# Synchronisation of the modulation and gate matmuls with the loads of wmod in the first body of the adaLN block

A Trainium2 kernel in raw Bass, reviewed for correctness before it was run.

## The reference

~~~python
import numpy as np
import jax
import jax.numpy as jnp
def _softmax(x, axis=-1):
    return jax.nn.softmax(x, axis=axis)
def _gelu(x):
    return jax.nn.gelu(x, approximate=True)
def _silu(x):
    return jax.nn.silu(x)
def _sigmoid(x):
    return jax.nn.sigmoid(x)
def _layernorm(x, axis=-1, eps=1e-05):
    m = jnp.mean(x, axis=axis, keepdims=True)
    v = jnp.var(x, axis=axis, keepdims=True)
    return (x - m) / jnp.sqrt(v + eps)
def _scatter_add(tgt, idx, src, axis=0):
    return tgt.at[idx].add(src)
def _segment_sum(src, seg, n):
    return jax.ops.segment_sum(src, seg, n)
kernel_name = 'mk_adaln_d1_jaxref_r8_e26deb'
def setup_inputs(seed: int=0):
    np.random.seed(seed)
    _w = jnp.asarray
    def _L0_attn_setup():
        import jax, jax.numpy as jnp
        import numpy as np
        DIM = 256
        HEADS = 16
        HEAD_DIM = DIM // HEADS
        KVC = 64
        QC = 128
        B, S = (2, 256)
        ROPE_BASE = 10000.0
        def apply_rope(x):
            b, s, h, d = x.shape
            half = d // 2
            inv_freq = 1.0 / ROPE_BASE ** (jnp.arange(0, d, 2, dtype=jnp.float32) / d)
            ang = jnp.arange(s, dtype=jnp.float32)[:, None] * inv_freq[None, :]
            cos = jnp.cos(ang)[None, :, None, :].astype(x.dtype)
            sin = jnp.sin(ang)[None, :, None, :].astype(x.dtype)
            xs = x.reshape(b, s, h, half, 2)
            x0, x1 = (xs[..., 0], xs[..., 1])
            r0 = x0 * cos - x1 * sin
            r1 = x1 * cos + x0 * sin
            return jnp.stack([r0, r1], axis=-1).reshape(b, s, h, d)
        key = jax.random.key(seed)
        ks = jax.random.split(key, 9)
        def w(k, shape):
            fan_in = shape[0]
            return jax.random.normal(k, shape, dtype=jnp.float32) / np.sqrt(fan_in)
        return {'x': jax.random.normal(ks[0], (B, S, DIM), dtype=jnp.float32), 'w_kv_down': w(ks[1], (DIM, KVC)), 'w_kv_up_k': w(ks[2], (KVC, HEADS * HEAD_DIM)), 'w_kv_up_v': w(ks[3], (KVC, HEADS * HEAD_DIM)), 'w_q_down': w(ks[4], (DIM, QC)), 'w_q_up': w(ks[5], (QC, HEADS * HEAD_DIM)), 'w_k_rope': w(ks[6], (DIM, HEAD_DIM)), 'w_q_rope': w(ks[7], (DIM, HEAD_DIM)), 'w_out': w(ks[8], (HEADS * HEAD_DIM, DIM))}
    _L0_attn_in = _L0_attn_setup()
    def _L0_ffn_setup():
        import jax, jax.numpy as jnp
        import numpy as np
        B, S, D, H = (4, 256, 256, 1024)
        def fwht(x):
            orig_shape = x.shape
            n = orig_shape[-1]
            x = x.reshape(-1, n)
            h = 1
            while h < n:
                xb = x.reshape(-1, n // (2 * h), 2, h)
                a = xb[:, :, 0, :]
                b = xb[:, :, 1, :]
                x = jnp.stack([a + b, a - b], axis=2).reshape(-1, n)
                h *= 2
            scale = jnp.asarray(1.0 / np.sqrt(n), dtype=x.dtype)
            return (x * scale).reshape(orig_shape)
        key = jax.random.key(seed)
        kx, k1, k2, k3 = jax.random.split(key, 4)
        x = jax.random.normal(kx, (B, S, D), dtype=jnp.float32)
        W1 = jax.random.normal(k1, (H, D), dtype=jnp.float32) * (1.0 / np.sqrt(D))
        W2 = jax.random.normal(k2, (D, H), dtype=jnp.float32) * (1.0 / np.sqrt(H))
        W3 = jax.random.normal(k3, (H, D), dtype=jnp.float32) * (1.0 / np.sqrt(D))
        return {'x': x, 'W1': W1, 'W2': W2, 'W3': W3}
    _L0_ffn_in = _L0_ffn_setup()
    _L0_c = _w((lambda *s: np.random.randn(*s).astype(np.float32) * 0.05)(8, 256))
    _L0_wmod = _w((lambda *s: np.random.randn(*s).astype(np.float32) * 0.05)(256, 6 * 256) * 256 ** (-0.5))
    _d = {'L0_attn_x': _L0_attn_in['x'], 'L0_attn_w_kv_down': _L0_attn_in['w_kv_down'], 'L0_attn_w_kv_up_k': _L0_attn_in['w_kv_up_k'], 'L0_attn_w_kv_up_v': _L0_attn_in['w_kv_up_v'], 'L0_attn_w_q_down': _L0_attn_in['w_q_down'], 'L0_attn_w_q_up': _L0_attn_in['w_q_up'], 'L0_attn_w_k_rope': _L0_attn_in['w_k_rope'], 'L0_attn_w_q_rope': _L0_attn_in['w_q_rope'], 'L0_attn_w_out': _L0_attn_in['w_out'], 'L0_ffn_W1': _L0_ffn_in['W1'], 'L0_ffn_W2': _L0_ffn_in['W2'], 'L0_ffn_W3': _L0_ffn_in['W3'], 'L0_c': _L0_c, 'L0_wmod': _L0_wmod}
    _x0 = _d['L0_attn_x']
    _d['L0_attn_x'] = jax.random.normal(jax.random.fold_in(jax.random.key(seed), 1), (8, 512, 256), dtype=_x0.dtype)
    del _x0
    return _d
def reference(L0_attn_x, L0_attn_w_kv_down, L0_attn_w_kv_up_k, L0_attn_w_kv_up_v, L0_attn_w_q_down, L0_attn_w_q_up, L0_attn_w_k_rope, L0_attn_w_q_rope, L0_attn_w_out, L0_ffn_W1, L0_ffn_W2, L0_ffn_W3, L0_c, L0_wmod):
    def _L0_attn_ref(x, w_kv_down, w_kv_up_k, w_kv_up_v, w_q_down, w_q_up, w_k_rope, w_q_rope, w_out):
        import jax, jax.numpy as jnp
        import numpy as np
        DIM = 256
        HEADS = 16
        HEAD_DIM = DIM // HEADS
        KVC = 64
        QC = 128
        B, S = (2, 256)
        ROPE_BASE = 10000.0
        def apply_rope(x):
            b, s, h, d = x.shape
            half = d // 2
            inv_freq = 1.0 / ROPE_BASE ** (jnp.arange(0, d, 2, dtype=jnp.float32) / d)
            ang = jnp.arange(s, dtype=jnp.float32)[:, None] * inv_freq[None, :]
            cos = jnp.cos(ang)[None, :, None, :].astype(x.dtype)
            sin = jnp.sin(ang)[None, :, None, :].astype(x.dtype)
            xs = x.reshape(b, s, h, half, 2)
            x0, x1 = (xs[..., 0], xs[..., 1])
            r0 = x0 * cos - x1 * sin
            r1 = x1 * cos + x0 * sin
            return jnp.stack([r0, r1], axis=-1).reshape(b, s, h, d)
        b, s, _ = x.shape
        kv_latent = x @ w_kv_down
        k_c = (kv_latent @ w_kv_up_k).reshape(b, s, HEADS, HEAD_DIM)
        v_c = (kv_latent @ w_kv_up_v).reshape(b, s, HEADS, HEAD_DIM)
        k_r = jnp.broadcast_to((x @ w_k_rope)[:, :, None, :], (b, s, HEADS, HEAD_DIM))
        k_r = apply_rope(k_r)
        k = jnp.concatenate([k_c, k_r], axis=-1)
        q_c = (x @ w_q_down @ w_q_up).reshape(b, s, HEADS, HEAD_DIM)
        q_r = jnp.broadcast_to((x @ w_q_rope)[:, :, None, :], (b, s, HEADS, HEAD_DIM))
        q_r = apply_rope(q_r)
        q = jnp.concatenate([q_c, q_r], axis=-1)
        scale = 1.0 / np.sqrt(2 * HEAD_DIM)
        scores = jnp.einsum('bqhd,bkhd->bhqk', q, k) * scale
        attn = jax.nn.softmax(scores, axis=-1)
        out = jnp.einsum('bhqk,bkhd->bqhd', attn, v_c).reshape(b, s, HEADS * HEAD_DIM)
        return out @ w_out
    def _L0_ffn_ref(x, W1, W2, W3):
        import jax, jax.numpy as jnp
        import numpy as np
        B, S, D, H = (4, 256, 256, 1024)
        def fwht(x):
            orig_shape = x.shape
            n = orig_shape[-1]
            x = x.reshape(-1, n)
            h = 1
            while h < n:
                xb = x.reshape(-1, n // (2 * h), 2, h)
                a = xb[:, :, 0, :]
                b = xb[:, :, 1, :]
                x = jnp.stack([a + b, a - b], axis=2).reshape(-1, n)
                h *= 2
            scale = jnp.asarray(1.0 / np.sqrt(n), dtype=x.dtype)
            return (x * scale).reshape(orig_shape)
        up_gate = jnp.einsum('bsd,hd->bsh', x, W1)
        up_lin = jnp.einsum('bsd,hd->bsh', x, W3)
        hidden = jax.nn.silu(up_gate) * up_lin
        hidden = fwht(hidden)
        out = jnp.einsum('bsh,dh->bsd', hidden, W2)
        return out
    x = L0_attn_x
    mod = (_silu(L0_c) @ L0_wmod).reshape(L0_c.shape[0], 6, 1, -1)
    sa, ca, ga, sb, cb, gb = (mod[:, 0], mod[:, 1], mod[:, 2], mod[:, 3], mod[:, 4], mod[:, 5])
    ga = (2 * (ga >= 0) - 1) * jnp.maximum(jnp.abs(ga), 0.25)
    gb = (2 * (gb >= 0) - 1) * jnp.maximum(jnp.abs(gb), 0.25)
    h = _layernorm(x, axis=-1) * (1 + ca) + sa
    x = x + ga * _L0_attn_ref(h, L0_attn_w_kv_down, L0_attn_w_kv_up_k, L0_attn_w_kv_up_v, L0_attn_w_q_down, L0_attn_w_q_up, L0_attn_w_k_rope, L0_attn_w_q_rope, L0_attn_w_out)
    h = _layernorm(x, axis=-1) * (1 + cb) + sb
    x = x + gb * _L0_ffn_ref(h, L0_ffn_W1, L0_ffn_W2, L0_ffn_W3)
    return x
_drawn_inputs = setup_inputs
def setup_inputs(seed=0):
    import zlib
    import numpy as np
    out = dict(_drawn_inputs(seed))
    spreads = {}
    factors = {'L0_attn_w_k_rope': 4.194, 'L0_attn_w_q_rope': 4.242}
    for name, (base, spread) in spreads.items():
        noise = np.random.default_rng([zlib.crc32(name.encode()), seed]).standard_normal(out[name].shape)
        drawn = base * np.exp(spread * noise) if base else spread * noise
        out[name] = jnp.asarray(drawn.astype(out[name].dtype))
    for name, factor in factors.items():
        out[name] = (out[name] * factor).astype(out[name].dtype)
    return out
~~~

## The kernel before

This version failed with a data race:

~~~text
RaceCondition: Single-core race (core 0)
READ(wmod_sb) without proper synchronization with prior op WRITE(wmod_sb) that updates wmod_b to 16, but this READ only waited on wmod_b >= 0. The prior op is SDMA packets on HWDGE queue of SP (qSPDynamicHW) engines 0,1,2,3,4,5,6,7,8,9,10,11,12,13,14,15 (#6 on engine 0).
Prior Instruction I-58 :  SP DMACopy out=[dt.float32@wmod_sb_set+512:[[4096, 128], [2048, 2], [1, 1024]]] in=[dt.float32@wmod_set+512:[[1536, 128], [196608, 2], [1, 1024]]] queue=qSPDynamicHW mode=Copy oob_is_err=True cce_op=AluOpType.bypass single_packet=False ant_dge_precooked=True  update:S[wmod_b]+=16
Current Instruction I-534 :  PE Matmult out=[dt.float32@ps_set+2048:[[4096, 8], [1, 256]]] in=[dt.float32@wmod_sb_set+512:[[4096, 128], [1, 256]], dt.float32@silu_ct_set:[[16, 128], [1, 8]]] start_tensor_calc=True stop_tensor_calc=False tile_size=(128, 32) tile_position=(0, 0) 
~~~

Parts that the change does not touch are left out, as marked.

~~~python
import concourse.bass as bass
from concourse import mybir
from contextlib import ExitStack
def adaln_block(nc, x_in, first_in, wmod, wq_in, wb_in, w1t, w3t, w2t, trig_in, hada_in, out):
    f32 = mybir.dt.float32
    f32r = mybir.dt.float32r
    ALU = mybir.AluOpType
    ACT = mybir.ActivationFunctionType
    AX = mybir.AxisListType
    P = 128
    B, S, D = x_in.shape
    TT = S // P
    DT = D // P
    HD = trig_in.shape[0] // 4
    HEADS = D // HD
    LAT = P - trig_in.shape[0]
    HID = w1t.shape[1]
    HT = HID // P
    J = 4
    NG = HEADS // J
    STEPS = NG * TT
    LEAD = 6
    PART = 2 * HD
    MROW = 3 * PART
    SCALE = float(1.0 / (2 * HD) ** 0.5)
    EPS = 1e-5
    TILES = J * STEPS
    STACK_DMAS = 3 + 6
    LOADED = 16 * STACK_DMAS
    FW = HT * D // S
    MAXB, SCB, PVB, MISC = 0, 3, 6, 7
    GB, UB, OB = 0, 2, 4
    ctx = ExitStack()
    sem = lambda name: ctx.enter_context(nc.semaphore(name))
    sb = lambda name, shape, dt=f32: ctx.enter_context(nc.sbuf_tensor(name, shape, dt))
    flat = lambda t: t.rearrange("p a s -> p (a s)")
    with ctx:
        ps = ctx.enter_context(nc.psum_tensor("ps", [P, 8, 512], f32))
        inv_dram = nc.dram_tensor("inv_dram", (2 * J, S), f32, kind="Internal").ap()
        gates_dram = nc.dram_tensor("gates_dram", (B, 2 * D), f32, kind="Internal").ap()
# ... lines 41 to 51 left out
        Q_LO, Q_HI, K_HI, K_LO = range(4)
# ... lines 53 to 61 left out
        QS = J * S // P
# ... lines 63 to 73 left out
        def layer(*tensors):
            with ExitStack() as region:
                return [region.enter_context(nc.sbuf_tensor(*tensor)) for tensor in tensors]
# ... lines 77 to 86 left out
        _, wmod_sb, wq_raw, wb_raw, _, hid_lo = layer(
            ("places_0_to_2", [P, (NG - 1) * J * 2 * S], f32), ("wmod_sb", [P, DT, 6 * D + 2 * D], f32),
            ("wq_raw", [P, 2 * D], f32), ("wb_raw", [P, 4 * D], f32), ("rest_of_probs", [P, 2 * J * S - 6 * D], f32),
            ("hid_lo", [P, HT, S], f32r))
        first_in_sb, wmod_a, wmod_b, w_in, trig_in_sb = (sem(n) for n in ("first_in_sb", "wmod_a", "wmod_b", "w_in", "trig_in_sb"))
        x_first, x_second, x_rest = sem("x_first"), sem("x_second"), sem("x_rest")
        silu_c = sem("silu_c")
# ... lines 94 to 123 left out
        TASKS = [
# ... lines 125 to 130 left out
        FIRST, SECOND = ("ln", "nxt"), ("cur", "ln", "nxt")
        MIDDLE, LAST = ("prev", "cur", "ln", "nxt"), ("prev", "cur", "ln", "ffn")
# ... lines 133 to 138 left out
            def at(self, step):
                return [t[1] for t in self.tasks if t[0] == step]
            def used(self, name):
                uses = lambda kinds: sum(t[2] in kinds for t in TASKS)
                here = [t[1] for t in self.tasks].index(name)
                if self.kinds == FIRST:
                    return here
                if self.kinds == SECOND:
                    return uses(FIRST) + here
                return self.b * uses(MIDDLE) + (uses(FIRST) + uses(SECOND) - uses(MIDDLE) + here)
        def bank_read(name, n):
            if name == "kvrope":
                return [(kv_lo_done, n + 1), (rope_mul, 2 * n + 2)]
            i = int(name[-1])
            if name[:2] == "fw":
                return [(fw_scaled, i + 1)]
            if name[0] in "qk":
                return [(lo_done, 4 * n + (2 * i + (name[0] == "k") + 1))]
            kind, each = {"hT": (h_ready, DT), "v": (v_evac, 2), "out": (y_gated_done, 2), "maxT": (neg_ready, NG)}[name[:-1]]
            return [(kind, each * n + i + 1)]
        def task_before(k, name):
            sequence = {"prev": k.b - 1, "cur": k.b, "nxt": k.b + 1, "ln": k.b + 1, "ffn": 0}
            here = [(t[1], sequence[t[2]]) for t in k.tasks]
            at = [t[0] for t in here].index(name)
            if at:
                return here[at - 1]
            if k.kinds == FIRST:
                return None
            kinds = {SECOND: FIRST, MIDDLE: SECOND, LAST: MIDDLE}[k.kinds]
            before = [t for t in TASKS if t[2] in kinds][-1]
            return before[1], sequence[before[2]] - 1
        def on(engine, body):
            body(Body(-1, FIRST))
            body(Body(0, SECOND))
            with engine.Fori(1, B - 2) as b:
                body(Body(b, MIDDLE))
            body(Body(B - 2, MIDDLE, (0, 1)))
            body(Body(B - 1, LAST))
        def turns(*backward):
            turn, direction = [0], 1
            for at in range(1, TILES):
                if at in backward:
                    direction = -direction
                turn.append(turn[at - 2] if at in backward else (turn[at - 1] + direction) % 3)
            return turn, [next(d for d in range(1, TILES) if turn[at - d] == turn[at]) for at in range(TILES)]
        long_steps = (3, 11)
        sc_turn, sc_ago = turns(*(J * s + 2 for s in long_steps))
        max_turn, max_ago = turns(*(J * ((s + LEAD) % STEPS) + 3 for s in long_steps))
        def on2(engine, body):
            body(0, True)
            with engine.Fori(1, B - 1) as b:
                body(b, True)
            body(B - 1, False)
        def wait(engine, semaphore, value):
            if not isinstance(value, int) or value > 0:
                engine.wait_ge(semaphore, value)
        def max_at(body, s):
            u = s + LEAD
            if u < STEPS:
                return (body.b, u // TT, u % TT) if body.cur else None
            return (body.b + 1, (u - STEPS) // TT, u % TT) if body.nxt else None
        def terms_of(a, b):
            return ((a[0], b[0]), (a[1], b[0]), (a[0], b[1]))
        transpose_at = lambda first_body: HT - 1 if first_body else 4
        TAIL_OUT_AT = HT - 2
        NORMALISE_AT = [(7, 0), (7, 2), (8, 0), (8, 2), (11, 0)]
        block = ctx.enter_context(nc.Block())
        @block.sync
        def _(sp):
            sp.dma_start(first[:, :], first_in).then_inc(first_in_sb, 16)
            sp.dma_start(x[:, 0, :, :], x_in[0].rearrange("(t p) d -> p t d", p=P)).then_inc(x_first, 16)
            wmod_rows = wmod.rearrange("(t p) n -> p t n", p=P)
            sp.dma_start(wmod_sb[:, :, 0:2 * D], wmod_rows[:, :, 0:2 * D]).then_inc(wmod_a, 16)
            sp.dma_start(wq_raw[:, :], wq_in).then_inc(w_in, 16)
            sp.dma_start(wb_raw[:, :], wb_in).then_inc(w_in, 16)
            sp.dma_start(trig[LAT:P, :], trig_in).then_inc(trig_in_sb, 16)
            sp.dma_start(wmod_sb[:, :, 2 * D:6 * D], wmod_rows[:, :, 2 * D:6 * D]).then_inc(wmod_b, 16)
            sp.dma_start(x[:, 1, :, :], x_in[1].rearrange("(t p) d -> p t d", p=P)).then_inc(x_second, 16)
            def move(to, source, signals):
                sp.dma_start(to.bitcast(f32), source.bitcast(f32)).then_inc(signals, 16)
            def load_stack(n, g, before):
                if g == 0:
                    wait(sp, rlo_done, n + 1)
                if before:
                    wait(sp, sc_full, TILES * (n - 1) + J * TT * (g + 1))
                wait(sp, lo_done, 2 * (2 * n + (g // 2 + 1)))
                rows, t = slice(J * HD * (g % 2), J * HD * (g % 2 + 1)), g // 2
                for part, (one, two) in enumerate(((Q_HI, K_HI), (Q_HI, K_LO), (Q_LO, K_HI))):
                    to = PART * part
                    move(stack[g][to:to + HD, :, :, :].rearrange("p j a s -> p (j a s)"),
                         parts[rows, t, one:two + 1:two - one, :], stack_loaded[g])
                for part, sources in enumerate(((r_hi, r_hi), (r_hi, r_lo), (r_lo, r_hi))):
                    to = PART * part + HD
                    for a, src in enumerate(sources):
                        move(stack[g][to:to + HD, :, a, :],
                             src[a * HD:(a + 1) * HD, :].rearrange("p (o s) -> p o s", o=1).to_broadcast([HD, J, S]),
                             stack_loaded[g])
            def load_max(n, g):
                wait(sp, neg_ready, NG * n + g + 1)
                move(stack[g][MROW:MROW + 1, :, 0, :], neg_max[:, :], max_loaded)
            def part_pv(n, g):
                i, rows = g // 2, slice(J * HD * (g % 2), J * HD * (g % 2 + 1))
                wait(sp, pv_copied, NG * n + g + 1)
                if g == 2:
                    wait(sp, attn_lo_done, DT * n)
                sp.dma_start(attn[rows, i, :], pv_sb[0:P:2, :]).then_inc(pv_parted, 16)
                sp.dma_start(sums[:, g % 2, :], pv_sb[1:P:2 * HD, :]).then_inc(pv_parted, 16)
            def spread_inverses(n, i):
                wait(sp, recip_done, DT * (n + 1) if i else DT * n + 1)
                sp.dma_start(inv_dram.rearrange("(a j) (r q) -> (j r) a q", a=2, q=QS), sums[:, :, :]).then_inc(inv_sent, 16)
                wait(sp, inv_sent, 16 * (DT * n + i + 1))
                sp.dma_start(inv[:, i, :], inv_dram.rearrange("h (o s) -> h o s", o=1)
                             .to_broadcast([2 * J, HD, S])).then_inc(inv_loaded, 16)
            def load_gate(row, which):
                sp.dma_start(gate_now[:, :], gates_dram[row, which * D:(which + 1) * D]
                             .rearrange("(o d) -> o d", o=1).to_broadcast([P, D])).then_inc(gate_loaded, 16)
            def body(k):
                if k.prev:
                    wait(sp, y_gated_done, 2 * (k.b - 1))
                    part_pv(k.b - 1, NG - 1)
                    load_gate(k.b - 1, 0)
                if k.cur:
                    load_stack(k.b, NG - 1, k.prev)
                    load_max(k.b, 1)
                if k.prev:
                    wait(sp, attn_lo_done, DT * (k.b - 1) + 1)
                    spread_inverses(k.b - 1, 1)
                if k.ffn:
                    sp.wait_ge(stack_loaded[NG - 1], LOADED * B)
                    sp.dma_start(w3_raw[:, :, :], w3t.rearrange("(t p) h -> p t h", p=P)).then_inc(w_loaded[1], 16)
                if k.cur:
                    part_pv(k.b, 0)
                if k.ffn:
                    sp.wait_ge(sc_full, TILES * k.b + J * TT)
                    sp.dma_start(w2_raw[:, :, :], w2t.rearrange("(t p) d -> p t d", p=P)).then_inc(w_loaded[2], 16)
                if k.cur:
                    load_max(k.b, 2)
                if k.ffn:
                    sp.dma_start(w1_raw[:, :, :], w1t.rearrange("(t p) h -> p t h", p=P)).then_inc(w_loaded[0], 16)
                if k.nxt:
                    load_stack(k.b + 1, 0, k.cur)
                if k.cur:
                    part_pv(k.b, 1)
                if k.nxt:
                    load_stack(k.b + 1, 1, k.cur)
                if k.cur:
                    load_max(k.b, 3)
                    spread_inverses(k.b, 0)
                if k.nxt:
                    load_stack(k.b + 1, 2, k.cur)
                if k.cur:
                    part_pv(k.b, 2)
                if k.nxt:
                    load_max(k.b + 1, 0)
                if not k.cur:
                    sp.wait_ge(gate_sb, 1)
                    sp.dma_start(gates_dram, gate_row).then_inc(gates_sent, 16)
                    for b in range(2, B):
                        sp.dma_start(x[:, b, :, :], x_in[b].rearrange("(t p) d -> p t d", p=P)).then_inc(x_rest, 16)
                    sp.dma_start(hada[:, :], hada_in).then_inc(x_rest, 16)
                    sp.wait_ge(gates_sent, 16)
            on(sp, body)
            sp.wait_ge(y_gated_done, 2 * (B - 1))
            part_pv(B - 1, NG - 1)
            load_gate(B - 1, 0)
            spread_inverses(B - 1, 1)
            sp.wait_ge(y_gated_done, 2 * B)
            for b in range(B):
                wait(sp, out_free, TT * b)
                load_gate(b, 1)
                pieces = 1 if b < B - 1 else 2
                for i in range(pieces):
                    tiles = slice(i * TT // pieces, (i + 1) * TT // pieces)
                    sp.wait_ge(res_done, TT * b + tiles.stop)
                    sp.dma_start(out[b].rearrange("(t p) d -> p t d", p=P)[:, tiles, :], x[:, b, tiles, :]).then_inc(stored, 16)
            sp.wait_ge(stored, 16 * (B + 1))
        @block.tensor
        def _(pe):
            def modulation(bank, chunks):
                for i, chunk in enumerate(chunks):
                    for t in range(DT):
                        col = chunk * D + t * P
                        for kt in range(DT):
                            last = nc.tensor.matmul(ps[:, bank, (i * DT + t) * B:(i * DT + t + 1) * B],
                                                    wmod_sb[:, kt, col:col + P], silu_ct[:, kt, :],
                                                    start=kt == 0, stop=kt == DT - 1)
                last.then_inc(mod_psum, 1)
            pe.wait_ge(silu_c, 1)
            pe.wait_ge(wmod_a, 16)
            modulation(MISC, (0, 1))
            def query_weights():
                pe.wait_ge(w_in, 32)
                for t in range(DT):
                    last = nc.tensor.matmul(ps[:, PVB, t * D:(t + 1) * D], wq_raw[:, t * P:(t + 1) * P],
                                            wq_raw[:, D:2 * D], start=True, stop=True)
                last.then_inc(wq_psum, 1)
            def later_modulation():
                pe.wait_ge(wmod_b, 16)
                modulation(SCB, (3, 4))
            def raw_gates():
                for i, chunk in enumerate((2, 5)):
                    for kt in range(DT):
                        last = nc.tensor.matmul(ps[0:B, SCB + 1, i * D:(i + 1) * D], silu_ct[:, kt, :],
                                                wmod_sb[:, kt, chunk * D:(chunk + 1) * D],
                                                start=kt == 0, stop=kt == DT - 1)
                last.then_inc(gate_psum, 1)
            def product(dst, pairs, n_terms, start=True):
                for i, (a, b) in enumerate(pairs):
                    last = nc.tensor.matmul(dst, a, b, start=start and i == 0, stop=i == n_terms - 1)
                return last
            def transposed(bank, n):
                for t in range(TT):
                    last = nc.tensor.transpose(ps[:, bank, t * P:(t + 1) * P], xn[:, t, n * P:(n + 1) * P], ident)
                return last
            def project_out(bank, n):
                for i in range(2):
                    tokens = slice((2 * n + i) * P, (2 * n + i + 1) * P)
                    pairs = [(a[:, kt, tokens], w[:, 2 + kt, :])
                             for a, w in terms_of((attn_hi, attn_lo), (wb_hi, wb_lo)) for kt in range(DT)]
                    last = product(ps[:, bank, i * D:(i + 1) * D], pairs, len(pairs))
                return last
            def prob_v(b, s):
                pg, pt = divmod(s, TT)
                wait(pe, exp_done, TILES * b + J * (s + 1))
                if pt == 0:
                    wait(pe, v_ready, NG * b + pg + 1)
                    wait(pe, pv_copied, NG * b + pg)
                for j in range(J):
                    last = nc.tensor.matmul(ps[2 * HD * j:2 * HD * (j + 1), PVB, :],
                                            v_ones[:, pt, J * pg + j, :, :].rearrange("p d o -> p (d o)"),
                                            probs[:, s % 2, j, :], start=pt == 0, stop=pt == TT - 1)
                last.then_inc(pv_done, 1)
            def task(k, name):
                bank = MISC
                before = task_before(k, name)
                if before:
                    for semaphore, count in bank_read(*before):
                        wait(pe, semaphore, count)
                n = int(name[-1]) if name[-1].isdigit() else 0
                if name[:2] == "hT":
                    wait(pe, xn_done, 2 * (k.b + 2))
                    last = transposed(bank, n)
                elif name == "kvrope":
                    wait(pe, h_hi_done, DT * (k.b + 2))
                    wait(pe, h_lo_done, DT * (k.b + 2))
                    pairs = [(w[:, t, :], h[:, t, :]) for w, h in terms_of((wkr_hi, wkr_lo), (h_hi, h_lo)) for t in range(DT)]
                    last = product(ps[:, bank, :], pairs, len(pairs))
                elif name[0] == "q":
                    pairs = [(w[:, t, n * P:(n + 1) * P], h[:, t, :])
                             for w, h in terms_of((wq_hi, wq_lo), (h_hi, h_lo)) for t in range(DT)]
                    last = product(ps[:, bank, :], pairs, len(pairs))
                elif name[0] == "k":
                    wait(pe, kv_lo_done, k.b + 2)
                    cols = slice(n * P, (n + 1) * P)
                    last = product(ps[:, bank, :], [(wb_hi[:, 0, cols], kv[:, :]), (wb_lo[0:LAT, 0, cols], kv[0:LAT, :])], 2)
                elif name[0] == "v":
                    for i in range(2):
                        tokens = slice((2 * n + i) * P, (2 * n + i + 1) * P)
                        last = product(ps[:, bank, i * D:(i + 1) * D],
                                       [(kv[:, tokens], wb_hi[:, 1, :]), (kv[0:LAT, tokens], wb_lo[0:LAT, 1, :])], 2)
                elif name[:4] == "maxT":
                    nb = k.b + 1 if n == 0 else k.b
                    wait(pe, max_free, TILES * nb + J * TT * (n + 1))
                    for t in range(TT):
                        last = nc.tensor.transpose(ps[0:J, bank, t * P:(t + 1) * P], maxima[n % 2][:, t, :], ident)
                elif name[:2] == "fw":
                    pe.wait_ge(w_loaded[2], 16)
                    last = nc.tensor.matmul(ps[:, bank, :], hada[:, :], w2_raw[:, :, :].rearrange("p t d -> p (t d)")[:, n * S:(n + 1) * S],
                                            start=True, stop=True)
                else:
                    wait(pe, attn_lo_done, DT * k.b)
                    last = project_out(bank, n)
                last.then_inc(misc_full, 1)
            def body(k):
                if k.kinds == SECOND:
                    pe.wait_ge(ones_set, NG)
                    pe.wait_ge(consts, 2)
                    pe.wait_ge(mod_sb, 4)
                    pe.wait_ge(gate_sb, 1)
                for s in range(STEPS):
                    g, kt = divmod(s, TT)
                    ahead = max_at(k, s)
                    if k.kinds == FIRST and s == 0:
                        pe.wait_ge(mod_sb, 2)
                    if k.kinds == FIRST and s == 2:
                        query_weights()
                    if k.kinds == FIRST and s == 3:
                        pe.wait_ge(w_hi_done, 2)
                        pe.wait_ge(w_lo_done, 2)
                    if k.kinds == FIRST and s == 4:
                        pe.wait_ge(wq_lo_done, 1)
                    if k.kinds == FIRST and s == 6:
                        later_modulation()
                    if k.kinds == FIRST and s == 5:
                        raw_gates()
                    def max_tile(j):
                        n, mg, qt = ahead
                        if qt == 0 and j == 0:
                            wait(pe, stack_loaded[mg], LOADED * (n + 1))
                        at = J * (TT * mg + qt) + j
                        tile = TILES * n + at
                        wait(pe, max_free, tile + (1 - max_ago[at]))
                        nc.tensor.matmul(ps[:, MAXB + max_turn[at], :], stack[mg][0:MROW, j, 0, qt * P:(qt + 1) * P],
                                         stack[mg][0:MROW, j, 1, :], start=True, stop=True).then_inc(max_full, 1)
                    def score_tile(j):
                        if kt == 0 and j == 0:
                            wait(pe, max_loaded, 16 * (NG * k.b + g + 1))
                        at = J * s + j
                        wait(pe, exp_done, TILES * k.b + (at + 1 - sc_ago[at]))
                        nc.tensor.matmul(ps[:, SCB + sc_turn[at], :], stack[g][0:MROW + 1, j, 1, kt * P:(kt + 1) * P],
                                         stack[g][0:MROW + 1, j, 0, :], start=True, stop=True).then_inc(sc_full, 1)
                    for j, tile in ((0, max_tile), (0, score_tile), (1, max_tile), (1, score_tile), (2, max_tile),
                                    (2, score_tile), (3, max_tile), (3, score_tile)):
                        if (j, tile) == (2, score_tile):
                            for name in k.at(s):
                                task(k, name)
                            if s > 0 and k.cur:
                                prob_v(k.b, s - 1)
                            if s == 0 and k.prev:
                                prob_v(k.b - 1, STEPS - 1)
                        if ahead if tile is max_tile else k.cur:
                            tile(j)
            on(pe, body)
            def body2(b, nxt):
                n = b + B
                wait(pe, h_hi_done, DT * (n + 1))
                wait(pe, h_lo_done, DT * (n + 1))
                first_body = isinstance(b, int) and b == 0
                for m in range(HT):
                    cols = slice(m * P, (m + 1) * P)
                    for bank, full, read, (w_hi, w_lo), split in (
                            (GB, gate_full, silu_done, (w1_hi, w1_lo), w1_split),
                            (UB, up_full, hid_done, (w3_hi, w3_lo), w3_split)):
                        if first_body and m == 0:
                            pe.wait_ge(split, DT)
                        wait(pe, read, HT * b + m - 1)
                        pairs = [(w[:, kt, cols], h[:, kt, :])
                                 for w, h in terms_of((w_hi, w_lo), (h_hi, h_lo)) for kt in range(DT)]
                        product(ps[:, bank + m % 2, :], pairs, len(pairs)).then_inc(full, 1)
                        if first_body and m == 0 and bank == GB:
                            prob_v(B - 1, STEPS - 1)
                    if first_body and m == TAIL_OUT_AT:
                        pe.wait_ge(attn_lo_done, DT * B)
                        pe.wait_ge(neg_ready, NG * B)
                        pe.wait_ge(fw_scaled, FW)
                        pe.wait_ge(pv_copied, NG * B)
                        for i, bank in enumerate((MISC, PVB)):
                            project_out(bank, i).then_inc(tail_full, 1)
                    if m == transpose_at(first_body) and nxt:
                        wait(pe, out_free, TT * b)
                        wait(pe, xn_done, 2 * (n + 2))
                        for t2 in range(DT):
                            transposed(OB + t2, t2).then_inc(t_full, 1)
                if first_body:
                    pe.wait_ge(y_gated_done, 2 * B)
                    pe.wait_ge(w2_split, DT)
                wait(pe, h_ready, DT * (n + 2) if nxt else DT * (n + 1))
                wait(pe, out_free, TT * b)
                for m in range(HT):
                    wait(pe, hid_hi_done, HT * b + m + 1)
                    wait(pe, hid_lo_done, HT * b + m + 1)
                    for t in range(TT):
                        rows = slice(t * P, (t + 1) * P)
                        for i, (h, w) in enumerate(terms_of((hid_hi, hid_lo), (w2_hi, w2_lo))):
                            last = nc.tensor.matmul(ps[:, OB + t, 0:D], h[:, m, rows], w[:, m, :],
                                                    start=m == 0 and i == 0, stop=m == HT - 1 and i == 2)
                        if m == HT - 1:
                            last.then_inc(out_full, 1)
            on2(pe, body2)
        @block.scalar
        def _(act):
            act.wait_ge(first_in_sb, 16)
            nc.scalar.activation(silu_ct[:, :, :].rearrange("p t b -> p (t b)"), ct, ACT.Silu).then_inc(silu_c, 1)
            nc.scalar.copy(flat(wkr_hi[:, :, :]), wkr_raw).then_inc(w_hi_done, 1)
            act.wait_ge(w_in, 32)
            nc.scalar.copy(flat(wb_hi[:, :, :]), wb_raw[:, :]).then_inc(w_hi_done, 1)
            def modulate(n, i, bank):
                if i == 0:
                    wait(act, mod_copied, n + 1)
                nc.scalar.activation(h_raw[:, i, :], ps[:, bank, :], ACT.Identity,
                                     scale=mod_now[:, 2 + i:3 + i], bias=mod_now[:, i:i + 1]).then_inc(h_ready, 1)
            def h_hi_part(n, i):
                wait(act, h_ready, DT * n + i + 1)
                nc.scalar.copy(h_hi[:, i, :], h_raw[:, i, :]).then_inc(h_hi_done, 1)
            def copy_pv(n, g):
                wait(act, pv_done, STEPS * n + TT * (g + 1))
                wait(act, pv_parted, 32 * (NG * n + g))
                nc.scalar.copy(pv_sb[:, :], ps[:, PVB, :]).then_inc(pv_copied, 1)
            def attn_hi_part(n, i):
                wait(act, norm_done, DT * n + i + 1)
                wait(act, y_gated_done, 2 * n)
                nc.scalar.copy(attn_hi[:, i, :], attn[:, i, :]).then_inc(attn_hi_done, 1)
            def body(k):
                for s in range(STEPS):
                    if k.kinds == FIRST and s == 3:
                        act.wait_ge(wq_psum, 1)
                        nc.scalar.copy(flat(wq_hi[:, :, :]), ps[:, PVB, :]).then_inc(w_hi_done, 1)
                    for j in range(J):
                        if s % TT == 0 and j == J - 1:
                            if s == 0 and k.prev:
                                copy_pv(k.b - 1, NG - 1)
# ... lines 540 to 900 left out
def kernel(**inputs):
# ... lines 902 to 905 left out
    S, HD = arr["L0_attn_x"].shape[1], arr["L0_attn_w_k_rope"].shape[1]
# ... lines 907 to 912 left out
    sign = np.tile(np.array([-1.0, 1.0], np.float32), HD // 2)[:, None]
# ... lines 914 to 917 left out
    J = 4
# ... lines 919 to 937 left out
    for name, a in data.items():
        a = np.ascontiguousarray(a)
        arrays[name] = a
        args.append(nc.dram_tensor(name, a.shape, mybir.dt.from_np(a.dtype), kind="ExternalInput").ap())
    args.append(nc.dram_tensor("out", data["x_in"].shape, mybir.dt.float32, kind="ExternalOutput").ap())
# ... lines 943 to 945 left out
~~~

## The change

The tensor engine computes the raw attention and FFN gates (chunks 2 and 5 of the modulation) early in the first body, before the second shift and scale pair is computed. Those columns of `wmod_sb` arrive with the second weight DMA, which signals `wmod_b`. `raw_gates` therefore waits for that DMA itself, so it no longer depends on running after `later_modulation`.

~~~diff
--- before.py
+++ after.py
@@ -335,8 +335,9 @@
             def later_modulation():
                 pe.wait_ge(wmod_b, 16)
                 modulation(SCB, (3, 4))
             def raw_gates():
+                pe.wait_ge(wmod_b, 16)
                 for i, chunk in enumerate((2, 5)):
                     for kt in range(DT):
                         last = nc.tensor.matmul(ps[0:B, SCB + 1, i * D:(i + 1) * D], silu_ct[:, kt, :],
                                                 wmod_sb[:, kt, chunk * D:(chunk + 1) * D],
~~~

## The check

The check is the build for the chip, then a run in the instruction-level simulator with its race detector on. The run must end, and the outputs must be finite and agree with the reference within bounds. The ways it can end:

A. it passes
B. a data race: two accesses to the same memory (SBUF, PSUM or DRAM) that nothing orders, a PSUM bank conflict among them
C. a semaphore race: a wait that different increments can meet, or an increment or clear that is not ordered with a wait and can change what the wait sees
D. deadlock or hang: instructions wait on each other for ever, whether the build finds the cycle, the simulator stops, or the run times out
E. NaN or inf turns up in an output or on the way
F. wrong values: finite, but they differ from the reference by more than the check allows
G. a read of memory that was never written or still holds another tile's data, or an access out of bounds
H. the build refuses the kernel: no space, an operand or instruction that the hardware rules do not allow, or a check of the builder such as low-precision accumulation
I. the chip stops the program with an error

## The review, before the run

Sizes: S=512, D=256, so DT=2, TT=4, NG=4, STEPS=16 and B=8.

**The reported race.** `wmod_sb[:, :, 2 * D:6 * D]` (columns 512 to 1535) is written by one SP DMA that adds 16 to `wmod_b`. `raw_gates` reads chunk 2 (512:768) and chunk 5 (1280:1536), both inside that range. It is called at `s == 5`, while the only earlier wait for this DMA sat in `later_modulation` at `s == 6`. `pe.wait_ge(wmod_b, 16)` now precedes the first gate matmul. Sixteen is the full count of the only DMA on this semaphore, so no partial completion can meet it. Chunks 3 and 4 keep their own wait, and chunks 0 and 1 come under `wmod_a`. The other operand, `silu_ct`, is covered by `pe.wait_ge(silu_c, 1)`.

**Deadlock from the new wait.** The `wmod_b` DMA is the seventh that SP issues, and SP executes no wait before it. PE can stall at step 5 but cannot be part of a cycle through this wait. The second wait at step 6 is then already met. Neither wait consumes the count.

**Gates now run before the later modulation.** This deserves the most suspicion, in case `gate_sb >= 1` no longer implies that chunks 3 and 4 have been read.
- In the shown layer, `wmod_sb` has 2·2048 = 4096 floats per partition, exactly one place of J·2·S = 4096, after three such places. It therefore most likely shares bytes with `stack[3]`. `wq_raw`, `wb_raw` and the rest add up to 4096, the size of `probs`.
- SP writes `stack[3]` in SECOND through `load_stack(0, 3, ...)`. Before that, in FIRST, it runs `load_max(0, 0)`, which waits `neg_ready >= 1`.
- That needs `maxT0`, which waits for 16 freed max tiles. With LEAD=6, PE issues those tiles at steps 10 to 13 of FIRST, after `later_modulation` at step 6 in the same in-order stream. The overwrite is ordered after the reads without relying on `gate_sb`.
- `probs` is written only after score tiles. PE reaches those in SECOND behind `mod_sb >= 4` and `gate_sb >= 1`.

**PSUM banks.** `raw_gates` writes bank 4, partitions 0 to 7. `later_modulation` writes bank 3. In FIRST, max tiles use banks 0 to 2, tasks use bank 7 and the query weights use bank 6; there are no score tiles. Score tiles first touch banks 3 to 5 in SECOND, after PE has waited for `mod_sb` and `gate_sb`. The two gate groups in bank 4 run one after the other on disjoint columns, so the second start flag spoils no open sum.

**Consumers not shown.** `mod_psum` reaches 2 at step 6 and `gate_psum` reaches 1 at step 5. If a consumer takes modulation first and gates second, it only reads the gates late. PE waits for `gate_sb` and for `mod_sb >= 4` only at the start of SECOND. A cycle would arise, for example, if the vector or scalar stream waited for `mod_psum >= 2` before evacuating a task whose successor PE issues before step 6. A race would need a consumer that treats `gate_psum` as proof of the later modulation. Neither can be excluded from the shown text, but the separate semaphores make both unlikely. This is the least trustworthy place.

**SP after the gates.** `gates_dram` is written after `gate_sb`, and `gates_sent` is waited for before SECOND. The loads of `x[:, b]` and `hada` also come after `load_max(0, 0)`, so they inherit its ordering.

**Numerics.** No operand or shape changes. The gates are fp32 matmuls whose values are far below 0.25, so only their sign matters. A flip needs a value very close to zero and is improbable. Reading landed weights can only improve the result.

**Build.** One extra semaphore wait adds no memory and no new instruction form.

Chances: A 0.82, B 0.07, C 0.01, D 0.03, E 0.01, F 0.03, G 0.01, H 0.01, I 0.01.

Forecast: A

## The result

The version passed the check.

## Why

**The reported read.** The tool named a PE matmul into `ps_set+2048`. Banks hold 512 floats, so that is bank 4, and eight partitions with 256 columns match `ps[0:B, SCB + 1, ...]` in `raw_gates`. The read starts at `wmod_sb_set+512`, which is chunk 2, and it had "only waited on wmod_b >= 0".

The source prints `if k.kinds == FIRST and s == 6:` above `if k.kinds == FIRST and s == 5:`. The tests are on `s`, so the gates run one step before `later_modulation`, which held the only wait on that DMA.

**Why the new line closes it.** `pe.wait_ge(wmod_b, 16)` now stands ahead of the first gate matmul. One DMA signals `wmod_b`, and it writes columns `2 * D:6 * D`. Chunks 2 and 5 are columns 512:768 and 1280:1536, both inside that range.

The waits PE had already passed prove nothing about this transfer: `wmod_a` and `w_in` belong to other DMAs. The Trainium skill's page "DMA: Bandwidth & Descriptors" says that a shared queue does not make DMAs finish in order, and that only the full 16 means the data has landed. A smaller threshold, or `wmod_a` in place of `wmod_b`, would leave the same hole (not run). The run without the line failed; the run with it passed. That pair decides the cause.

**No deadlock.** The `wmod_b` DMA is the seventh that SP issues, and no SP wait stands before it. The semaphore is not lowered, so the second wait, at step 6, is already met.

**Reuse of the bytes of `wmod_sb`.** By its size, 4096 floats per partition after three places of 4096, it probably shares bytes with `stack[3]`; the allocation of `stack` is not printed. SP first loads `stack[3]` in SECOND. Before that it runs `load_max(0, 0)`, which waits `neg_ready >= 1`. That needs `maxT0`, whose `wait(pe, max_free, TILES * nb + J * TT * (n + 1))` is 16 for `nb` = 0. PE issues those sixteen max tiles at steps 10 to 13 of FIRST, after both modulation calls. Loading `stack[3]` before `load_max(0, 0)` would take this chain away and leave only the waits inside `load_stack` (not run).

**Reuse of banks 3 and 4.** The first score tiles in SECOND take turn 0 (bank 3) and turn 1 (bank 4). Their own wait is `at + 1 - sc_ago[at]`, which is at most 0 for `at` = 0 and 1, so `wait` emits nothing. The printed waits that stand for the read-out of the modulation and the gates are `pe.wait_ge(mod_sb, 4)` and `pe.wait_ge(gate_sb, 1)` at the start of SECOND. Tile 0 also waits for `max_loaded`, but that chain runs through streams that are not printed. Without the second, nothing printed would show that the gates are read out before a score tile overwrites them (not run).

**Open sums.** The two gate groups in bank 4 run one after the other on disjoint columns. The second start flag clears status bits but finds no sum in progress.

**Not settled.** The consumers of `mod_psum` and `gate_psum` are left out, so what raises `mod_sb` and `gate_sb` is known only through the pass. The result gives no error figures, so the margin on the values is unknown.

## On a chip

No chip run is shown. By the reference, the gates matter mainly through their signs: with the drawn scales the products are around 0.001 and are lifted to magnitude 0.25, so a rounding difference on the chip could flip a value very near zero. Nothing shown measures how likely that is.

## The review in hindsight

The forecast was right. The deciding step compared the columns of chunks 2 and 5 with the columns of the second `wmod` DMA, and saw that sixteen is the full count of the only transfer on `wmod_b`. The review then closed the deadlock by position, as "SP executes no wait before it", and traced the reuse of `stack[3]` through `load_max(0, 0)` instead of leaning on `gate_sb`.

One flaw is real. The heading "Gates now run before the later modulation" and the phrase "no longer implies" present that order as new. The change moves no call: the steps 5 and 6 are the same in both versions, and that order is what exposed the race.

On the banks, the review cited the waits at the start of SECOND but did not work out that the score tiles' own waits come to nothing for tiles 0 and 1. Of the printed waits, those two lines are therefore the ones that show the read-out is done.

## What to carry to other kernels

In an unrolled loop with tests on the step, order the calls by step number, not by their place in the source; a wait inside one call does not cover a call that runs before it. For each read of a loaded buffer, match the columns read to the DMA that writes them, and wait for that DMA's full count (the sum of the counts where DMAs in flight share the semaphore), because DMAs on one queue need not finish in order. When adding a wait, check that the signalling engine can reach the signal without needing anything that the waiter does at or after that wait.
